# A change to a kernel

A Trainium2 kernel in raw Bass. Each change is traced through the code before it is run; then its result is given, and at the end why.

## The inputs

From the reference program:

~~~python
kernel_name = 'mk_adaln_ffn_d2_seqx_r8_3b3c16'
~~~

The reference program's inputs, by name, type and shape:

~~~text
x: float32 [32, 32, 256]
itok_B_0_7: int32 [32]
L0_cond_weights: float32 [8, 32, 32]
L0_ffn_Wr: float32 [8, 256]
L0_ffn_Wg: float32 [8, 176, 256]
L0_ffn_Wu: float32 [8, 176, 256]
L0_ffn_Wd: float32 [8, 256, 176]
L1_cond_Wg: float32 [256, 1024]
L1_cond_Wu: float32 [256, 1024]
L1_cond_Wd: float32 [1024, 256]
L1_cond_Ag: float32 [8, 256, 16]
L1_cond_Bg: float32 [8, 16, 1024]
L1_cond_Au: float32 [8, 256, 16]
L1_cond_Bu: float32 [8, 16, 1024]
L1_cond_Ad: float32 [8, 1024, 16]
L1_cond_Bd: float32 [8, 16, 256]
L1_ffn_router_w: float32 [16, 256]
L1_ffn_w_gate: float32 [16, 256, 176]
L1_ffn_w_up: float32 [16, 256, 176]
L1_ffn_w_down: float32 [16, 176, 256]
L1_ffn_sh_gate: float32 [256, 704]
L1_ffn_sh_up: float32 [256, 704]
L1_ffn_sh_down: float32 [704, 256]
L1_ffn_sh_gate_w: float32 [256, 1]
~~~

## The kernel

This version passes the check below. Parts that the changes do not touch are left out, as marked.

~~~python
from contextlib import ExitStack
import numpy as np
import concourse.bass as bass
from concourse import mybir
F32 = mybir.dt.float32
F32R = mybir.dt.float32r
BF16 = mybir.dt.bfloat16
I32 = mybir.dt.int32
U32 = mybir.dt.uint32
ALU = mybir.AluOpType
ACT = mybir.ActivationFunctionType
AX_X = mybir.AxisListType.X
P = 128
H = 256
KH = H // P
B, S = 32, 32
N = B * S
NT = N // P
HALF = N // 2
BG = P // S
# ... lines 21 to 26 left out
CAP = max(1, int(1.25 * (N * 2 / E0)))
E1, K1 = 16, 4
# ... lines 29 to 35 left out
SLOT_TILES = N * K1 // P + E1 - 1
RING = 4
AHEAD = RING + 2
HALF_I = I_EXP // 2
GU_N = 2 * I_EXP
SLOT_COLS = SLOT_TILES + SLOT_TILES % 2
VALUES = 3
# ... lines 43 to 46 left out
WMAX = max(WIDTH.values())
# ... lines 48 to 51 left out
SM_SPLIT = SM_BD + H
SM_R0 = 0
SM_R1 = SM_R0 + KH * E0
R_N = SM_R1 + KH * LOGIT1
WD_CUTS = (0, NT * ROUTE_N // (2 * H), -(-NT * (2 * ROUTE_N + SLOT_COLS) // (2 * H)), E1)
WD_EXPERTS = ((WD_CUTS[2], WD_CUTS[3]), (WD_CUTS[0], WD_CUTS[1]), (WD_CUTS[1], WD_CUTS[2]))
CS_ID, CS_TRI, CS_N = 0, P, 2 * P
CI_IOTA, CI_BLK, CI_AD = 0, E1, E1 + BG
CI_N = CI_AD + 4
CT_LT, CT_THR = 0, E1 * E1
# ... lines 62 to 68 stand in the diff
W1_SPLITS = E1 // SPLIT_EXP
def build(nc, d):
    with ExitStack() as ctx:
        def sb(name, shape, dt=F32):
            return ctx.enter_context(nc.sbuf_tensor(name, shape, dt))
        def sem(name):
            return ctx.enter_context(nc.semaphore(name))
        cst = sb("cst", [P, CS_N])
        cst0 = sb("cst0", [P, CI_N])
        idx_i = sb("idx_i", [P, B], I32)
# ... lines 79 to 81 left out
        cst1 = sb("cst1", [P, CT_N])
        def sb_under(name, shape, dt):
            with nc.sbuf_tensor(name, shape, dt) as store:
# ... lines 85 to 87 left out
        w1_gu1 = sb("w1_gu1", [P, E1 * GU_N])
        oh_val_store = sb_under("oh_val_store", [P, 2 * NT * ROUTE_N], F32R)
        w1_dn = sb("w1_dn", [P, E1 * 2 * H])
        def carve(store, sizes):
            at, parts_of = 0, []
            for n in sizes:
                parts_of.append(store[:, at:at + n])
                at += n
            return parts_of
        comb_b0, comb_b1, combT, small = carve(w1_raw, [N, N, N, SM_SPLIT])
        wsel8, wblk, *prod = carve(w1_gu1, [NT * S * SUBJ, NT * P] + [HALF] * 4)
        wsel8 = wsel8.rearrange("p (t d j) -> p t d j", t=NT, d=S)
        wblk = wblk.rearrange("p (t b d) -> p t b d", t=NT, b=BG)
        comb_b = [comb_b0, comb_b1]
# ... lines 102 to 108 stand in the diff
        la_hi, la_lo = (v.rearrange("p (j n) -> p j n", j=2) for v in (la_hi, la_lo))
        routers = sb("routers", [P, R_N])
        wsub = sb("wsub", [P, SUBJ, S])
        xT = sb("xT", [P, KH, N])
        oh_row_store = sb_under("oh_row_store", [P, 2 * NT * P], F32R)
        act_f = sb("act_f", [P, KH, N])
        act_hi = sb("act_hi", [P, KH, N], F32R)
        act_lo = sb("act_lo", [P, KH, N], F32R)
        idx_ti = sb("idx_ti", [P, NT], I32)
# ... lines 118 to 131 left out
        r_oh = sb("r_oh", [P, K1, NT, E1])
        r_ohb = sb("r_ohb", [P, K0, NT, E0], BF16)
        r_kept = sb("r_kept", [P, K1, NT, E1])
# ... lines 135 to 137 left out
        sg_b = sb("sg_b", [P, N])
# ... lines 139 to 145 left out
        slot = sb("slot", [P, NT, E1])
        slot_k = sb("slot_k", [P, K1, NT])
        slot_i = sb("slot_i", [P, K1, NT], I32)
        tile_i = sb("tile_i", [P, K1, NT], I32)
        row_i = sb("row_i", [P, K1, NT], I32)
        tile_k = sb("tile_k", [P, K1, NT])
        row_k = sb("row_k", [P, K1, NT])
        own_cmp = sb("own_cmp", [1, SLOT_TILES, E1])
        own_f = sb("own_f", [1, SLOT_TILES])
# ... lines 155 to 160 stand in the diff
        values = sb("values", [P, NT, K1, VALUES])
        get = [sb(f"get{i}", [P, 1], U32) for i in range(RING)]
        put = [sb(f"put{i}", [P, 1], U32) for i in range(RING)]
        w_raw = [sb(f"w_raw{i}", [P, WMAX]) for i in range(2)]
        w_hi = [sb(f"w_hi{i}", [P, WMAX], F32R) for i in range(2)]
        w_lo = [sb(f"w_lo{i}", [P, WMAX], F32R) for i in range(2)]
        silu = [sb(f"silu{i}", [P, HALF]) for i in range(2)]
        hid = [sb(f"hid{i}", [P, HALF]) for i in range(2)]
        hid_hi = [sb(f"hid_hi{i}", [P, HALF], F32R) for i in range(2)]
        hid_lo = [sb(f"hid_lo{i}", [P, HALF], F32R) for i in range(2)]
        oh_row = [v.rearrange("p (t r) -> p t r", t=NT) for v in carve(oh_row_store, [NT * P] * 2)]
        oh_val = [v.rearrange("p (t c) -> p t c", t=NT) for v in carve(oh_val_store, [NT * ROUTE_N] * 2)]
        oh_tile = oh_tile.rearrange("p (t c) -> p t c", t=NT)
        wide = slice(WIDTH[SH], WIDTH[SH] + H)
        xg = [w_raw[0][:, wide], w_raw[1][:, wide]] + carve(sb("xg", [P, 2 * H]), [H] * 2)
        xgT_hi = [sb(f"xgT_hi{i}", [P, P], F32R) for i in range(2)]
        xgT_lo = [sb(f"xgT_lo{i}", [P, P], F32R) for i in range(2)]
        xgT_1 = [sb(f"xgT_1{i}", [P, P]) for i in range(2)]
        t_silu = [silu[i][:, 0:I_EXP] for i in range(2)]
        t_hid = [hid[i][:, 0:I_EXP] for i in range(2)]
# ... lines 181 to 186 stand in the diff
        GU = [[bank(f"gu{s}{j}") for j in range(2)] for s in range(2)]
        HA = GU[1]
        logit_ps, rank_ps, combT_ps = GU[1][0], Y[0][1], Y[1]
        ROUTE, turn_ps = GU[1]
        at = np.cumsum([0, NT * LOGIT1, NT * E1, E1, ROUTE_N])
        logit1_ps, rank1_ps, count_ps, slot_ps = (ROUTE[:, a:b] for a, b in zip(at[:-1].tolist(), at[1:].tolist()))
        xgT_ps = [GU[1][1][:, i * H:(i + 1) * H] for i in range(2)]
        gu_ps = [GU[0][i][:, 0:GU_N] for i in range(2)]
        hidT_ps = [GU[1][0][0:HALF_I, i * H:(i + 1) * H] for i in range(2)]
        out_ps = [Y[0][i][:, 0:H] for i in range(2)]
        s_in = {k: sem("in_" + k) for k in ("cst", "idx", "small", "wsub", "xtok0", "xtok1", "xT", "cst0", "cst1", "routers", "idx_t")}
# ... lines 198 to 211 stand in the diff
        t_xh, t_xl = sem("tile_turned_hi"), sem("tile_turned_lo")
# ... lines 213 to 219 stand in the diff
        s_wg, s_w = sem("w_gate_up_split"), sem("w_split")
        s_small = sem("small_split")
        s_g, s_u, s_d = sem("gate_done"), sem("up_done"), sem("down_done")
        s_silu, s_prod, s_h = sem("silu_done"), sem("prod_done"), sem("hid_done")
        s_hh, s_hl = sem("hid_hi_done"), sem("hid_lo_done")
        s_chain = sem("dve_chain")
        s_soh, s_ws8 = sem("subjects_ready"), sem("half_selected")
        s_blk, s_xc = sem("wblk_ready"), sem("cond0_done")
# ... lines 228 to 238 left out
        def half(s):
            return slice(s * HALF, (s + 1) * HALF)
# ... lines 241 to 243 left out
        def run_tiles(eng, step):
            body = (SLOT_TILES - RING - AHEAD) // RING
            for i in range(RING):
                step(i, i)
            with eng.Fori(0, body) as r:
                for j in range(RING):
                    step(RING + j + RING * r, j)
            for i in range(RING + RING * body, SLOT_TILES):
                step(i, i % RING)
        def gu_cols(st):
            return slice(0, 2 * KIN[st] * P)
        def split_cols(q):
            return slice(q * SPLIT_EXP * GU_N, (q + 1) * SPLIT_EXP * GU_N)
        def dn_cols(st):
            return slice(2 * KIN[st] * P, WIDTH[st])
        def select_subject(eng, t):
            dim = [P, t.stop - t.start, S, SUBJ]
            return eng.tensor_tensor(wsel8[:, t], wsub[:].rearrange("p s d -> p d s").unsqueeze(1).broadcast_to(dim),
                                     subj_oh[:, t].unsqueeze(2).broadcast_to(dim), ALU.mult)
        def rows(tail):
            return slice(SH_TAIL if tail else 0, P)
        def tile(i):
            return bass.ds(i, 1)
        def isa(i, lo):
            return not isinstance(i, int) or i >= lo
# ... lines 269 to 283 left out
        def _(sp):
# ... lines 285 to 289 left out
            def raw(st, c, par):
                wait_pos(sp, s_w, c - 1)
                sp.dma_start(w_raw[par][:, 0:WIDTH[st]], d["w"][st][bass.ds(c - C0[st], 1)]
# ... lines 293 to 296 left out
            def combs(st, c, par):
                wait_pos(sp, s_h, 2 * c - 2)
                sp.dma_start(comb_b[par][:],
                             d["scr"][bass.ds((c - C0[st]) * (P // GRP), P // GRP)]
                             .unsqueeze(1).broadcast_to([P // GRP, GRP, N])).then_inc(s_comb[par], 16)
            raw_first(L0)
            sp.dma_start(idx_i[:], d["idx"].broadcast_to([P, B])).then_inc(s_in["idx"], 16)
# ... lines 304 to 308 left out
            sp.dma_start(xT[:], d["xT"]).then_inc(s_in["xT"], 16)
            sp.wait_ge(s_cmbS, 1)
            for c in range(2):
                for e in range(E0):
                    a, b = (min(max(r - c * P, 0), P) for r in (e * I_EXP, (e + 1) * I_EXP))
                    if a < b:
                        sp.dma_start(comb_b[c][a:b], combT[e:e + 1, :].unsqueeze(1).broadcast_to([1, b - a, N])
                                     ).then_inc(s_comb[c], 16)
            sp.dma_start(d["scr"].rearrange("(e g) n -> e g n", g=GPE),
                         combT[0:E0, :].unsqueeze(1).broadcast_to([E0, GPE, N])).then_inc(s_scr, 16)
            sp.wait_ge(s_scr, 16)
            def l0_chunk(c, par):
                combs(L0, c, par)
                raw(L0, c + 2, par)
            run_chunks(sp, L0, 2, NC[L0] - 2, l0_chunk)
# ... lines 324 to 331 stand in the diff
                n = W1_EXP * GU_N
                for j, w in enumerate((w1_raw, w1_gu1)):
                    sp.dma_start(w[:, bass.ds(k * n, n)], d["w1_gu"][:, bass.ds(j * E1 * GU_N + k * n, n)]
                                 ).then_inc(s_w1, 16)
            def cond_chunk(c, par):
                raw(COND, c, par)
                w1_piece(c - C0[COND])
            for k in range(2):
# ... lines 340 to 349 left out
            def w1_dn_piece(k):
                w = slice(*(e * 2 * H for e in WD_EXPERTS[k]))
                sp.dma_start(w1_dn[0:HALF_I, w], d["w1_dn"][:, w]).then_inc(s_w1d, 16)
            w1_dn_piece(0)
            sp.wait_ge(s_sgt, 1)
            sp.dma_start(d["sg"].rearrange("(t p) -> t p", p=P), sgT[:]).then_inc(s_sg, 16)
            sp.wait_ge(s_sg, 16)
            sp.dma_start(sg_b[:], d["sg"].unsqueeze(0).broadcast_to([P, N])).then_inc(s_sgb, 16)
            for c in range(C0[SH] + 5, C0[SH] + NC[SH]):
                raw(SH, c, c % 2)
            sp.wait_ge(s_slot, K1 - 1)
            w1_dn_piece(1)
            sp.wait_ge(s_slot, K1)
# ... lines 363 to 377 stand in the diff
            def low(st, c, par):
                for rounded, split, w in ((s_whi, s_wg, gu_cols(st)), (s_whd, s_w, dn_cols(st))):
                    pool.wait_ge(rounded, c + 1)
                    nc.gpsimd.tensor_tensor(w_lo[par][:, w], w_raw[par][:, w], w_hi[par][:, w].bitcast(F32),
                                            ALU.subtract).then_inc(split, 1)
            low(L0, 0, 0)
            low(L0, 1, 1)
            pool.wait_ge(s_in["small"], 16)
# ... lines 386 to 398 left out
                for q in (2 * k - 3, 2 * k - 2):
                    if 0 <= q < W1_SPLITS:
                        w1_low(q)
            def hold(sem_of, v):
                pool.wait_ge(sem_of, v)
                pool.sem_inc(s_held, 1)
            def gather(i, j):
                hold(t_get, i + 1)
# ... lines 407 to 436 stand in the diff
            def round_gate_up(st, c, par):
                act.wait_ge(s_raw[par], 8 * (c - par) + 16)
                wait_pos(act, s_d if st == COND else s_u, 2 * c - 2)
                w = gu_cols(st)
                A.activation(w_hi[par][:, w], w_raw[par][:, w], ACT.Copy).then_inc(s_whi, 1)
            def round_down(st, c, par):
                wait_pos(act, s_d, 2 * c - 2)
                w = dn_cols(st)
# ... lines 445 to 492 left out
            for s in range(2):
                for m in range(KH):
                    act.wait_ge(s_x1, s * KH + m + 1)
                    A.activation(act_hi[:, m, half(s)], xT[:, m, half(s)], ACT.Copy).then_inc(s_acth, 1)
            for s in range(2):
                for j in range(2):
                    act.wait_ge(s_lam, 2 * s + j + 1)
                    A.activation(la_hi[:, j, half(s)], la[:, j, half(s)], ACT.Copy).then_inc(s_lah, 1)
            chunk_of(COND)(C0[COND], C0[COND] % 2)
            units(COND, 1)
            for s in range(2):
                act.wait_ge(s_lam, 4 + s + 1)
                A.activation(la_hi[:, 0, half(s)], la[:, 0, half(s)], ACT.Copy).then_inc(s_lah, 1)
# ... lines 506 to 518 left out
            def turned_in(i, par):
                act.wait_ge(t_xT, i + 1)
                if isa(i, 2):
# ... lines 522 to 529 left out
            for n in range(2 * NC[SH]):
# ... lines 531 to 541 left out
                elif n <= 4:
                    turned(n - 1)
                elif n == 5:
# ... lines 545 to 548 left out
            def step(i, j):
                par = j % 2
                act.wait_ge(t_gu, i + 1)
                if isa(i, 2):
                    act.wait_ge(t_hd, i - 1)
                A.activation(t_silu[par], gu_ps[par][:, 0:I_EXP], ACT.Silu).then_inc(t_act, 1)
                if below(i, SLOT_TILES - 1):
                    turned_in(i + 1, 1 - par)
                if isinstance(i, int) and 1 <= i < 3:
                    act.wait_ge(s_bt, i)
                    for b in range(2):
                        t = (i - 1) * NT // 2 + 2 * b
                        A.activation(base[:, t:t + 2].rearrange("p t h -> p (t h)"), Y[b][i - 1][:],
                                     ACT.Copy).then_inc(s_bc, 1)
            run_tiles(act, step)
        @block.vector
        def _(dve):
            count = [0]
            def chain(ins):
                count[0] += 1
                ins.then_inc(s_chain, 1)
                dve.wait_ge(s_chain, count[0])
# ... lines 571 to 573 left out
            chain(V.tensor_copy(idx_t[:], idx_ti[:]))
            dve.wait_ge(s_in["cst0"], 16)
            V.tensor_tensor(subj_oh[:], cst0[:, CI_IOTA:CI_IOTA + SUBJ].unsqueeze(1).broadcast_to([P, NT, SUBJ]),
                            idx_t[:].unsqueeze(2).broadcast_to([P, NT, SUBJ]), ALU.is_equal).then_inc(s_soh, 1)
            dve.wait_ge(s_soh, 1)
            dve.wait_ge(s_in["wsub"], 16)
            for q in range(4):
                t = slice(q * NT // 4, (q + 1) * NT // 4)
                if q < 2:
                    chain(select_subject(V, t))
                else:
                    dve.wait_ge(s_ws8, 1)
                chain(V.reduce_sum(wsel[:, t], wsel8[:, t], axis=AX_X))
                dim = [P, NT // 4, BG, S]
                V.tensor_tensor(wblk[:, t], wsel[:, t].unsqueeze(2).broadcast_to(dim),
                                blkm.unsqueeze(1).unsqueeze(3).broadcast_to(dim), ALU.mult).then_inc(s_blk, 1)
            dve.wait_ge(s_in["idx"], 16)
            chain(V.tensor_copy(idx_f[:], idx_i[:]))
            V.tensor_scalar(lmask[:], idx_f[:], cst0[:, CI_AD:CI_AD + 1], None, ALU.is_equal).then_inc(s_cb16, 1)
# ... lines 593 to 595 left out
            def act_low(base, src):
                for s in range(2):
                    for m in range(KH):
                        dve.wait_ge(s_acth, base + s * KH + m + 1)
                        V.tensor_tensor(act_lo[:, m, half(s)], src(m, s), act_hi[:, m, half(s)].bitcast(F32),
                                        ALU.subtract).then_inc(s_actl, 1)
            def shift(lg, ne):
                chain(V.reduce_max(r_max[:], lg, axis=AX_X))
                return V.tensor_tensor(r_lg[:, :, 0:ne], lg, r_max[:].unsqueeze(2).broadcast_to([P, NT, ne]),
                                       ALU.subtract)
            def softmax(ne, j):
                dve.wait_ge(s_exp, j)
                chain(V.reduce_sum(r_sum[:], r_ex[:, :, 0:ne], axis=AX_X))
                chain(V.reciprocal(r_rec[:], r_sum[:]))
                chain(V.tensor_tensor(r_gate[:, :, 0:ne], r_ex[:, :, 0:ne],
                                      r_rec[:].unsqueeze(2).broadcast_to([P, NT, ne]), ALU.mult))
            def top(ne, between=None):
                for t in range(NT):
                    ins = V.max(r_top[:, t, :], r_gate[:, t, 0:ne])
                chain(ins)
# ... lines 616 to 619 left out
                chain(ins)
                chain(V.tensor_copy(r_idf[:], r_idx[:]))
            def onehot(out, ne, k):
                iota = cst0[:, CI_IOTA:CI_IOTA + ne].unsqueeze(1).broadcast_to([P, NT, ne])
                return V.tensor_tensor(out[:, k, :, 0:ne], iota,
                                       r_idf[:, :, k].unsqueeze(2).broadcast_to([P, NT, ne]), ALU.is_equal)
# ... lines 626 to 630 left out
            def product(st, n, s, out, tail=False):
# ... lines 632 to 634 left out
                V.tensor_tensor(out[rows(tail)], silu[s][rows(tail)], up[rows(tail)], ALU.mult).then_inc(s_prod, 1)
            def weigh(st, c, par, s, src):
                dve.wait_ge(s_prod, 2 * c + s + 1)
                dve.wait_ge(s_comb[par], 8 * (c - par) + COMB0[par])
                V.tensor_tensor(hid[s][:], src[:], comb_b[par][:, half(s)], ALU.mult).then_inc(s_h, 1)
# ... lines 640 to 663 left out
            for k in range(K0):
                ins = V.scalar_tensor_tensor(out=r_kept[:, k, :, 0:E0], in0=rank[:, k], scalar=float(CAP),
                                             in1=r_ohb[:, k], op0=ALU.is_le, op1=ALU.mult)
            chain(ins)
            for k in range(K0):
                ins = V.tensor_tensor(r_oh[:, k, :, 0:E0], r_kept[:, k, :, 0:E0],
                                      r_top[:, :, k].unsqueeze(2).broadcast_to([P, NT, E0]), ALU.mult)
            chain(ins)
            V.tensor_tensor(comb[:, :, 0:E0], r_oh[:, 0, :, 0:E0], r_oh[:, 1, :, 0:E0], ALU.add).then_inc(s_cmb, 1)
# ... lines 673 to 684 left out
                hid_low(2 + s, s)
            units(L0, 2)
            dve.wait_ge(s_in["xT"], 16)
            for s in range(2):
                dve.wait_ge(s_d, 2 * C0[COND] - 1 + s)
                for m in range(KH):
                    V.tensor_tensor(xT[:, m, half(s)], xT[:, m, half(s)], Y[m][s][:], ALU.add).then_inc(s_x1, 1)
                for m in range(KH):
# ... lines 693 to 699 stand in the diff
                V.tensor_tensor(la[:, j, half(s)].rearrange("p (b t) -> p b t", t=S),
                                ps[:].rearrange("p (b t) -> p b t", t=S), mask, ALU.mult).then_inc(s_lam, 1)
            def lora_low(j, s, done):
                dve.wait_ge(s_lah, done)
                V.tensor_tensor(la_lo[:, j, half(s)], la[:, j, half(s)], la_hi[:, j, half(s)].bitcast(F32),
                                ALU.subtract).then_inc(s_lal, 1)
            for s in range(2):
                for j in range(2):
# ... lines 708 to 722 left out
            chain(V.tensor_copy(r_logit[:], logit1_ps.rearrange("p (t e) -> p t e", t=NT)))
            V.tensor_scalar(r_lg[:, :, E1], r_logit[:, :, E1], -1.0, None, ALU.mult).then_inc(s_lgc, 1)
# ... lines 725 to 729 left out
            for k in range(K1):
                ins = onehot(r_oh, E1, k)
            chain(ins)
            V.tensor_tensor(r_kept[:, 0], r_oh[:, 0], r_oh[:, 1], ALU.add)
            V.reduce_sum(r_sum[:], r_top[:, :, 0:K1], axis=AX_X)
            chain(V.tensor_tensor(r_kept[:, 1], r_oh[:, 2], r_oh[:, 3], ALU.add))
            V.tensor_tensor(multi[:], r_kept[:, 0], r_kept[:, 1], ALU.add).then_inc(s_oh, 1)
            V.tensor_scalar(r_max[:], r_ex[:, :, E1], 1.0, None, ALU.add)
            chain(V.tensor_scalar(r_sum[:], r_sum[:], 1e-9, None, ALU.max))
            V.reciprocal(sg[:], r_max[:]).then_inc(s_cmb, 1)
            chain(V.reciprocal(r_rec[:], r_sum[:]))
            chain(V.tensor_tensor(r_top[:, :, 0:K1], r_top[:, :, 0:K1],
# ... lines 742 to 748 stand in the diff
            dve.wait_ge(s_in["cst1"], 16)
            dve.wait_ge(s_rank, 2)
            dim = [P, E1, NT]
            chain(V.tensor_tensor(r_thr[:], count_ps.unsqueeze(2).broadcast_to(dim),
                                  cst1[:, CT_THR:CT_THR + NT].unsqueeze(1).broadcast_to(dim), ALU.is_gt))
            chain(V.reduce_sum(tiles[:], r_thr[:], axis=AX_X))
            chain(V.tensor_tensor(r_cmp[:], tiles[:].unsqueeze(1).broadcast_to([P, E1, E1]),
                                  cst1[:, CT_LT:CT_LT + E1 * E1].rearrange("p (e f) -> p e f", e=E1), ALU.mult))
            chain(V.reduce_sum(ahead[:], r_cmp[:], axis=AX_X))
            V.tensor_tensor(upto[:], ahead[:], tiles[:], ALU.add)
            chain(V.tensor_scalar(first[:], ahead[:], float(P), -1.0, ALU.mult, ALU.add))
            chain(V.tensor_tensor(slot[:], rank1_ps.rearrange("p (t e) -> p t e", t=NT),
                                  first[:].unsqueeze(1).broadcast_to([P, NT, E1]), ALU.add))
            product(SH, 2 * c + 4, 0, hid[0])
            chain(V.tensor_tensor(r_kept[:].rearrange("p k t e -> p k (t e)"), r_oh[:].rearrange("p k t e -> p k (t e)"),
                                  slot[:].rearrange("p t e -> p (t e)").unsqueeze(1).broadcast_to([P, K1, NT * E1]),
                                  ALU.mult))
            hid_low(2 * c + 4, 0)
            chain(V.reduce_sum(slot_k[:], r_kept[:], axis=AX_X))
            chain(V.tensor_copy(slot_i[:], slot_k[:]))
            shift_by = P.bit_length() - 1
            V.tensor_scalar(tile_i[:], slot_i[:], shift_by, None, ALU.arith_shift_right)
            chain(V.tensor_scalar(row_i[:], slot_i[:], P - 1, None, ALU.bitwise_and))
            V.tensor_copy(tile_k[:], tile_i[:])
            chain(V.tensor_copy(row_k[:], row_i[:]))
            dim = [1, SLOT_TILES, E1]
            V.tensor_tensor(own_cmp[:], cst1[0:1, CT_TILE:CT_TILE + SLOT_TILES].unsqueeze(2).broadcast_to(dim),
                            upto[0:1, :].unsqueeze(1).broadcast_to(dim), ALU.is_ge).then_inc(s_own, 1)
            def slot_rows(k):
                if k >= 2:
                    dve.wait_ge(s_slot, k - 1)
                V.tensor_tensor(oh_row[k % 2], cst1[:, CT_ROW:CT_ROW + P].unsqueeze(1).broadcast_to([P, NT, P]),
                                row_k[:, k].unsqueeze(2).broadcast_to([P, NT, P]), ALU.is_equal)
            def slot_values(k):
                dim = [P, NT, SLOT_COLS]
                chain(V.tensor_tensor(oh_tile, cst1[:, CT_TILE:CT_TILE + SLOT_COLS].unsqueeze(1).broadcast_to(dim),
                                      tile_k[:, k].unsqueeze(2).broadcast_to(dim), ALU.is_equal))
                dim = [P, NT, VALUES, SLOT_COLS]
                V.tensor_tensor(oh_val[k % 2].rearrange("p t (v c) -> p t v c", v=VALUES),
                                oh_tile.unsqueeze(2).broadcast_to(dim),
                                values[:, :, k].unsqueeze(3).broadcast_to(dim), ALU.mult).then_inc(s_ohs, 1)
            n = 2 * c + 5
            for k in range(K1):
# ... lines 792 to 795 left out
            product(SH, n + K1, 1, hid[1])
            dve.wait_ge(s_own, 1)
            chain(V.reduce_sum(own_f[:], own_cmp[:], axis=AX_X))
            V.tensor_scalar(own[:], own_f[:], float(E1 - 1), None, ALU.min).then_inc(s_ids, 1)
            hid_low(n + K1, 1)
            def tokens(i, j):
                if isa(i, RING):
                    dve.wait_ge(t_xT, i - RING + 1)
# ... lines 804 to 814 stand in the diff
                dve.wait_ge(t_xTs, i + 1)
                V.tensor_tensor(xgT_lo[par][:], xgT_ps[par][:, 0:P], xgT_hi[par][:].bitcast(F32),
                                ALU.subtract).then_inc(t_xl, 1)
            c = C0[SH] + NC[SH] - 1
            product(SH, 2 * c, 0, hid[0], tail=True)
            hid_low(2 * c, 0, tail=True)
            product(SH, 2 * c + 1, 1, hid[1], tail=True)
            turned_low(0, 0)
            hid_low(2 * c + 1, 1, tail=True)
            gated = [base[:, s * NT // 2:(s + 1) * NT // 2].rearrange("p t h -> p (t h)")
                     .rearrange("p (m n) -> p m n", m=KH) for s in range(2)]
            def gate_shared(s):
                dve.wait_ge(s_sgb, 16)
                dve.wait_ge(s_d, 2 * (C0[SH] + NC[SH]) - 1 + s)
                for m in range(KH):
                    V.tensor_tensor(gated[s][:, m], Y[m][s][:], sg_b[:, half(s)], ALU.mult).then_inc(s_gated, 1)
            def add_x1(s):
                dve.wait_ge(s_gated, KH * (s + 1))
                for m in range(KH):
                    V.tensor_tensor(xT[:, m, half(s)], xT[:, m, half(s)], gated[s][:, m], ALU.add).then_inc(s_res, 1)
            gate_shared(0)
            def hidden(i, par):
                dve.wait_ge(t_act, i + 1)
                if isa(i, 2):
                    dve.wait_ge(t_hT, i - 1)
                V.tensor_tensor(t_hid[par], t_silu[par], gu_ps[par][:, I_EXP:GU_N], ALU.mult).then_inc(t_hd, 1)
# ... lines 841 to 847 stand in the diff
                dve.wait_ge(t_hT, SLOT_TILES if not below(i, SLOT_TILES - 2) else i + 1)
                if isa(i, 2):
                    dve.wait_ge(t_dn, i - 1)
                V.tensor_copy(t_hidT[par][:].rearrange("p k n -> p (k n)"), hidT_ps[par]).then_inc(t_hTs, 1)
            def step(i, j):
                hidden(i, j % 2)
                if below(i, SLOT_TILES - 1):
                    turned_low(i + 1, 1 - j % 2)
# ... lines 856 to 859 left out
                if isa(i, 1):
                    turned_hidden(i - 1, 1 - j % 2)
                if isa(i, 2):
                    output(i - 2, (j - 2) % RING)
                if below(i, SLOT_TILES - RING):
                    tokens(i + RING, j)
            run_tiles(dve, step)
            last = SLOT_TILES - 1
# ... lines 868 to 873 stand in the diff
            def mm3(out, w, x, start, stop):
                T.matmul(out, w[0], x[0], start=start, stop=False)
                T.matmul(out, w[0], x[1], start=False, stop=False)
                return T.matmul(out, w[1], x[0], start=False, stop=stop)
            def parts(t, *ix):
                return tuple(a[ix] for a in t)
            ACTV, SMALL, LA = (act_hi, act_lo), (small_hi, small_lo), (la_hi, la_lo)
            A = slice(None)
            for s in range(2):
                pe.wait_ge(s_in[f"xtok{s}"], 16)
                for t in range(s * NT // 2, (s + 1) * NT // 2):
                    pe.wait_ge(s_blk, t // 2 + 1)
                    for m in range(KH):
                        last = T.matmul(Y[m][s][:, (t % 4) * P:(t % 4 + 1) * P], x_tok[:, t, m * P:(m + 1) * P],
                                        wblk[:, t].rearrange("p b d -> p (b d)"), start=True, stop=True)
                last.then_inc(s_xc, 1)
            def logits(ps, done, off, ne):
                pe.wait_ge(s_in["routers"], 16)
                for t in range(NT):
                    if t % 4 == 0:
                        pe.wait_ge(s_actf, done + (t // 4 + 1) * KH)
                    for k in range(KH):
                        last = T.matmul(ps[:, t * ne:(t + 1) * ne], act_f[:, k, t * P:(t + 1) * P],
# ... lines 897 to 899 left out
            def comb_transposed():
                pe.wait_ge(s_cmb, 1)
                for t in range(NT):
                    ins = T.transpose(combT_ps[t // 4][0:E0, (t % 4) * P:(t % 4 + 1) * P], comb[:, t], eye)
                    if t % 4 == 3:
                        ins.then_inc(s_cmbT, 1)
            def ranks():
# ... lines 907 to 910 left out
                T.matmul(rank_ps[:, 0:total], tri[:], oh, start=True, stop=False)
                for b in range(1, K0 * NT):
                    last = T.matmul(rank_ps[:, b * E0:total], ones[:], oh[:, 0:total - b * E0], start=False,
                                    stop=b == K0 * NT - 1)
                last.then_inc(s_rank, 1)
            def gate_up(st, c, par, s, lora=False, between=None, tail=False):
# ... lines 917 to 923 left out
                if tail:
                    for k in range(K):
                        last = mm3(GU[0][s][:], parts((w_hi[par], w_lo[par]), A, slice(k * P, (k + 1) * P)),
# ... lines 927 to 929 left out
                for j, done in ((0, s_g), (1, s_u)):
                    if j and between:
                        between()
                    for k in range(K):
# ... lines 934 to 937 left out
                        last = mm3(pair(st, n, s)[j][:], parts((w_hi[par], w_lo[par]), A, slice(off, off + P)),
                                   x, k == 0, k == K - 1)
                    last.then_inc(done, 1)
            def down(st, c, par, s, start=False, stop=False, tail=False):
# ... lines 942 to 947 left out
                for m in order:
# ... lines 949 to 952 left out
                    last = mm3((Y[m][s] if m < KH else HA[s])[:], parts((w_hi[par], w_lo[par]), rows(tail), slice(off, off + P)),
# ... lines 954 to 991 left out
            for s in range(2):
                for j in range(2):
                    for k in range(KH):
# ... lines 995 to 997 left out
                        last = mm3(Y[j][s][:], parts(SMALL, A, slice(off, off + P)), parts(ACTV, A, k, half(s)),
# ... lines 999 to 1007 left out
            for s in range(2):
                pe.wait_ge(s_lal, 4 + s + 1)
                for m in range(KH):
                    off = SM_BD + m * P
                    last = mm3(Y[m][s][:], parts(SMALL, A, slice(off, off + P)), parts(LA, A, 0, half(s)), False, True)
                last.then_inc(s_bd, 1)
            def ranks1():
# ... lines 1015 to 1017 left out
                T.matmul(rank1_ps, tri[:], oh, start=True, stop=False)
                for b in range(1, NT):
                    T.matmul(rank1_ps[:, b * E1:total], ones[:], oh[:, 0:total - b * E1], start=False,
                             stop=b == NT - 1)
                for b in range(NT):
                    last = T.matmul(count_ps, ones[:], oh[:, b * E1:(b + 1) * E1], start=b == 0, stop=b == NT - 1)
                last.then_inc(s_rank, 1)
            def turn_gate():
                pe.wait_ge(s_cmb, 2)
                pe.wait_ge(s_x2c, 4)
                T.transpose(turn_ps[0:NT, 0:P], sg[:], eye).then_inc(s_sgp, 1)
            def slots(k):
                pe.wait_ge(s_ohs, k + 1)
                for t in range(NT):
                    last = T.matmul(slot_ps, oh_row[k % 2][:, t], oh_val[k % 2][:, t], start=k == 0 and t == 0,
                                    stop=k == K1 - 1 and t == NT - 1)
                last.then_inc(s_slot, 1)
            def turn_x2(b):
                if b:
                    pe.wait_ge(s_x2c, b)
                for t in range(2 * b, 2 * b + 2):
                    for m in range(KH):
                        last = T.transpose(turn_ps[:, (t % 2) * H + m * P:(t % 2) * H + (m + 1) * P],
                                           act_f[:, m, t * P:(t + 1) * P], eye)
                last.then_inc(s_x2t, 1)
            def turn_in(i, j):
                par = j % 2
                pe.wait_ge(t_in[j], 4 * (i - j) + 16)
                if isa(i, 2):
                    pe.wait_ge(t_xTs, i - 1)
                    pe.wait_ge(t_xl, i - 1)
                for k in range(KH):
                    last = T.transpose(xgT_ps[par][:, k * P:(k + 1) * P], xg[j][:, k * P:(k + 1) * P], eye)
# ... lines 1051 to 1081 left out
            def tile_gate_up(i, par, e):
                pe.wait_ge(t_xh, i + 1)
                if isa(i, 2):
                    pe.wait_ge(t_hd, i - 1)
                w_hi, w_lo = (w[:, bass.ds(e * GU_N, GU_N)] for w in (w1_hi, w1_lo))
                T.matmul(gu_ps[par], xgT_hi[par][:], w_hi, start=True, stop=False)
                T.matmul(gu_ps[par], xgT_hi[par][:], w_lo, start=False, stop=False)
                pe.wait_ge(t_xTs, i + 1)
                T.matmul(gu_ps[par], xgT_1[par][:], w1_gu1[:, bass.ds(e * GU_N, GU_N)], start=False, stop=False)
                pe.wait_ge(t_xl, i + 1)
                T.matmul(gu_ps[par], xgT_lo[par][:], w_hi, start=False, stop=True).then_inc(t_gu, 1)
            def turn_hidden(i, par):
                pe.wait_ge(t_hd, i + 1)
                if isa(i, 2):
                    pe.wait_ge(t_hTs, i - 1)
                for k in range(2):
                    last = T.transpose(hidT_ps[par][:, k * P:(k + 1) * P], t_hid[par][:, k * HALF_I:(k + 1) * HALF_I], eye)
                last.then_inc(t_hT, 1)
            def tile_down(i, par, e):
                pe.wait_ge(t_hTs, i + 1)
                if isa(i, 2):
                    pe.wait_ge(t_put, i - 1)
                for k in range(2):
                    last = T.matmul(out_ps[par], t_hidT[par][:, k], w1_dn[0:HALF_I, bass.ds((e * 2 + k) * H, H)],
# ... lines 1106 to 1109 left out
            def turn_base(s):
                pe.wait_ge(s_res, KH * (s + 1))
                for t in range(4):
                    for m in range(KH):
                        last = T.transpose(Y[t // 2][s][:, (t % 2) * H + m * P:(t % 2) * H + (m + 1) * P],
                                           xT[:, m, (4 * s + t) * P:(4 * s + t + 1) * P], eye)
                last.then_inc(s_bt, 1)
            def step(i, j, e, first=False, more=True):
# ... lines 1118 to 1122 left out
                if not first and below(i, SLOT_TILES - 1):
                    turn_in(i + 1, (j + 1) % RING)
                if isinstance(i, int) and 1 <= i < 3:
                    turn_base(i - 1)
                if isa(i, 2):
                    if isinstance(i, int) and i == 2:
                        pe.wait_ge(s_w1d, 16 * len(WD_EXPERTS))
                    if isinstance(i, int) and i < 4:
                        pe.wait_ge(s_bc, KH * (i - 1))
                    tile_down(i - 2, par, e[0])
                if isa(i, 1):
# ... lines 1134 to 1143 left out
            body = 2 * RING
            loops = (SLOT_TILES - RING - 1) // body
            end = RING + body * loops
            held = [pe.alloc_register(f"held_expert{k}") for k in range(3)]
            def hold(e):
                for reg, v in zip(held, e):
                    pe.reg_mov(reg, v)
            def take():
                return [pe.snap(reg, min_val=0, max_val=E1 - 1) for reg in held]
            for i in range(RING):
                e = step(i, i, e, first=i == 0)
            hold(e)
            with pe.Fori(0, loops) as r:
                e = take()
                for j in range(body):
                    e = step(RING + j + body * r, j % RING, e)
                hold(e)
            e = take()
            for i in range(end, SLOT_TILES):
                e = step(i, i % RING, e, more=i < SLOT_TILES - 1)
            last = SLOT_TILES - 1
# ... lines 1165 to 1167 left out
def chunks(gate, up, down):
    k, i = gate.shape
    n = i // P
    def cols(w):
        return w.reshape(k // P, P, n, P).transpose(2, 1, 0, 3).reshape(n, P, k)
    return np.ascontiguousarray(np.concatenate([cols(gate), cols(up), down.reshape(n, P, -1)], axis=2))
def on_partitions(w):
    return w.reshape(KH, P, -1).transpose(1, 0, 2)
def kernel(**inputs):
    import concourse.bacc as bacc
    from concourse.bass_utils import run_bass_kernel_spmd as run
    a = {k: np.asarray(v) for k, v in inputs.items()}
    x = a["x"].reshape(N, H)
    flat = lambda w: w.transpose(1, 0, 2).reshape(w.shape[1], -1)
    w0 = chunks(a["L0_ffn_Wg"].reshape(-1, H).T, a["L0_ffn_Wu"].reshape(-1, H).T,
                a["L0_ffn_Wd"].transpose(0, 2, 1).reshape(-1, H))
    lo_b = lambda w: w.reshape(SUBJ * RANK, -1)
    wc = chunks(np.concatenate([a["L1_cond_Wg"], lo_b(a["L1_cond_Bg"])]),
                np.concatenate([a["L1_cond_Wu"], lo_b(a["L1_cond_Bu"])]),
                np.concatenate([a["L1_cond_Wd"], flat(a["L1_cond_Ad"])], axis=1))
# ... lines 1188 to 1190 left out
    rest = np.zeros((1, P, WIDTH[SH]), np.float32)
    rest[0, :, 0:KH * P] = on_partitions(np.concatenate([sh[0][:, full:], sh[1][:, full:]], axis=1)).reshape(P, -1)
    rest[0, P - SH_TAIL:, 2 * KH * P:] = sh[2][full:]
    ws = np.concatenate([ws, rest])
    w1_gu = np.concatenate([a["L1_ffn_w_gate"], a["L1_ffn_w_up"]], axis=2)
    w1_gu = w1_gu.reshape(E1, KH, P, GU_N).transpose(2, 1, 0, 3).reshape(P, -1)
    w1_dn = a["L1_ffn_w_down"].reshape(E1, 2, HALF_I, H).transpose(2, 0, 1, 3).reshape(HALF_I, -1)
    la = np.stack([on_partitions(flat(a["L1_cond_Ag"])), on_partitions(flat(a["L1_cond_Au"]))], axis=2)
    small = np.concatenate([
        la.reshape(P, -1), lo_b(a["L1_cond_Bd"])], axis=1)
    routers = np.concatenate([
        on_partitions(a["L0_ffn_Wr"].T).reshape(P, -1),
        on_partitions(np.concatenate([a["L1_ffn_router_w"].T, a["L1_ffn_sh_gate_w"], np.zeros((H, 1), np.float32)],
                                     axis=1)).reshape(P, -1)], axis=1)
    cst = np.zeros((P, CS_N), np.float32)
    cst[:, CS_ID:CS_ID + P] = np.eye(P)
    cst[:, CS_TRI:CS_TRI + P] = np.triu(np.ones((P, P)))
    cst0 = np.zeros((P, CI_N), np.float32)
    cst0[:, CI_IOTA:CI_IOTA + E1] = np.arange(E1)
    cst0[np.arange(P), CI_BLK + np.arange(P) // S] = 1
    cst0[:, CI_AD] = np.arange(P) // RANK
    cst1 = np.zeros((P, CT_N), np.float32)
    cst1[:, CT_LT:CT_LT + E1 * E1] = np.tril(np.ones((E1, E1)), -1).reshape(-1)
# ... lines 1214 to 1220 stand in the diff
        "wsub": np.tile(a["L0_cond_weights"].transpose(1, 0, 2), (BG, 1, 1)),
        "x_tok": x.reshape(NT, P, H).transpose(1, 0, 2), "xT": on_partitions(x.T), "w0": w0, "wc": wc,
        "ws": ws,
    }
    arrays = {k: np.ascontiguousarray(v) for k, v in arrays.items()}
    nc = bacc.Bacc("TRN2", target_bir_lowering=False, num_devices=1)
    d = {k: nc.dram_tensor("in_" + k, v.shape, mybir.dt.from_np(v.dtype), kind="ExternalInput").ap()
         for k, v in arrays.items()}
    d["w"] = {L0: d["w0"], COND: d["wc"], SH: d["ws"]}
# ... lines 1230 to 1236 stand in the diff
    return r.results[0]["out"].reshape(B, S, H)
~~~

## The check

Each version is built for the chip and then run in the instruction-level simulator with its race detector on. The run must end, and the outputs must be finite and agree with the reference within bounds. A version can fail by a data race, a semaphore race, a deadlock, NaN or inf, wrong values, a read of memory that it has not written, or a refusal by the build. The simulator fills memory that was never written with NaN and refuses most reads of bytes that still belong to an earlier tile.

## Change 1, to the kernel above

~~~diff
--- before.py
+++ after.py
@@ -62,7 +62,8 @@
 CT_ROW = CT_THR + NT
 CT_TILE = CT_ROW + P
 CT_TOK = CT_TILE + SLOT_COLS
-CT_N = CT_TOK + NT
+CT_DUMP = CT_TOK + NT * K1
+CT_N = CT_DUMP + SLOT_TILES
 W1_PIECES = NC[COND]
 W1_EXP = E1 // W1_PIECES
 SPLIT_EXP = 2
@@ -102,7 +103,6 @@
         x_tok, la = carve(w1_dn[:, WD_CUTS[2] * 2 * H:], [NT * H, 2 * N])
         _, oh_tile = carve(w1_dn, [2 * NT * ROUTE_N, NT * SLOT_COLS])
         x_tok = x_tok.rearrange("p (t h) -> p t h", t=NT)
-        zeros = la
         la = la.rearrange("p (j n) -> p j n", j=2)
         w1_hi = sb("w1_hi", [P, E1 * GU_N], F32R)
         la_hi, la_lo, small_hi, small_lo = carve(w1_hi, [2 * N] * 2 + [SM_SPLIT] * 2)
@@ -155,6 +155,7 @@
         own = sb("own", [1, SLOT_TILES], I32)
         empty = sb("empty", [P, SLOT_TILES])
         get_f = sb("get_f", [P, SLOT_TILES])
+        get_i = sb("get_i", [P, SLOT_TILES], I32)
         put_f = sb("put_f", [P, SLOT_TILES])
         slot_w = sb("slot_w", [P, SLOT_TILES])
         weight_hi = sb("weight_hi", [P, NT, K1], F32R)
@@ -181,6 +182,8 @@
         t_hidT = [sb(f"t_hidT{i}", [HALF_I, 2, P]) for i in range(2)]
         t_out = [w_raw[i // 2][:, (i % 2) * H:(i % 2 + 1) * H] for i in range(RING)]
         base = act_f[:].rearrange("p k n -> p (k n)").rearrange("p (t h) -> p t h", t=NT)
+        y_all = xT[:].rearrange("p k n -> p (k n)").rearrange("p (t h) -> p t h", t=NT)
+        y_in = carve(w1_gu1, [K1 * H] * 5) + carve(w1_dn, [K1 * H] * 3)
         def bank(name):
             return ctx.enter_context(nc.psum_tensor(name, [P, 512], F32))
         Y = [[bank(f"y{m}{s}") for s in range(2)] for m in range(KH)]
@@ -198,14 +201,13 @@
         s_raw = [sem(f"raw_landed{i}") for i in range(2)]
         s_comb = [sem(f"comb_landed{i}") for i in range(2)]
         s_scr = sem("scratch_written")
-        s_zero, s_yb = sem("zeros_ready"), sem("y_b_zeroed")
         s_w1, s_w1d = sem("w1_gate_up_landed"), sem("w1_down_landed")
         s_w1h, s_w1l = sem("w1_hi_ready"), sem("w1_lo_ready")
         s_x2t, s_x2c, s_x2 = sem("x2_turned"), sem("x2_in_sbuf"), sem("x2_in_dram")
         s_ohs, s_slot, s_ids = sem("slot_onehots"), sem("slots_done"), sem("ids_ready")
         s_sgp, s_sgt = sem("sg_turned"), sem("sg_turned_sbuf")
         s_sg, s_sgb = sem("sg_in_dram"), sem("sg_spread")
-        s_bt, s_bc, s_base = sem("base_turned"), sem("base_in_sbuf"), sem("base_in_out")
+        s_bt, s_bc = sem("base_turned"), sem("base_in_sbuf")
         t_get = sem("get_ready")
         t_in = [sem(f"tile_landed{i}") for i in range(RING)]
         t_xT, t_xTs = sem("tile_turned"), sem("tile_turned_sbuf")
@@ -213,7 +215,8 @@
         t_gu, t_act, t_hd = sem("tile_gate_up"), sem("tile_silu"), sem("tile_hid")
         t_hT, t_hTs = sem("tile_hid_turned"), sem("tile_hid_sbuf")
         t_dn, t_put = sem("tile_down"), sem("tile_out_ready")
-        s_acc = [sem("y_b_added"), sem("out_added")]
+        s_y = [sem(f"choice_rows_written{j}") for j in range(RING)]
+        s_fin, s_red, s_fadd = [sem(f"choices_landed{t}") for t in range(NT)], sem("choices_summed"), sem("residual_added")
         s_held = sem("pool_held")
         s_out = sem("out_written")
         s_whi, s_whd = sem("w_hi_ready"), sem("w_hi_down_ready")
@@ -324,8 +327,6 @@
             for c in range(NC[L0] - 2, NC[L0]):
                 combs(L0, c, c % 2)
             sp.dma_start(cst1[:], d["cst1"]).then_inc(s_in["cst1"], 16)
-            sp.wait_ge(s_zero, 1)
-            sp.dma_start(d["y_b"].rearrange("(p t) h -> p (t h)", p=P), zeros).then_inc(s_yb, 16)
             raw_first(COND)
             sp.wait_ge(s_h, 2 * NC[L0])
             def w1_piece(k):
@@ -363,15 +364,17 @@
             for j in range(2):
                 sp.wait_ge(t_in[j], 16)
             w1_dn_piece(2)
-            out_tok = d["out"].rearrange("(t p) h -> p t h", p=P)
-            for s in range(2):
-                t = slice(s * NT // 2, (s + 1) * NT // 2)
-                sp.wait_ge(s_bc, KH * (s + 1))
-                sp.dma_start(out_tok[:, t], base[:, t]).then_inc(s_base, 16)
-            sp.wait_ge(s_out, 16)
+            for j in range(RING):
+                sp.wait_ge(s_y[j], 16 * len(range(j, SLOT_TILES, RING)))
+            for t in range(NT):
+                sp.dma_start(y_in[t], d["y_k"][t * P * K1:(t + 1) * P * K1].rearrange("(p k) h -> p (k h)", k=K1)
+                             ).then_inc(s_fin[t], 16)
+            for t in range(NT):
+                sp.wait_ge(s_fadd, t + 1)
+                sp.dma_start(d["out"][t * P:(t + 1) * P], base[:, t]).then_inc(s_out, 16)
+            sp.wait_ge(s_out, 16 * NT)
         @block.gpsimd
         def _(pool):
-            nc.gpsimd.memset(zeros, 0.0).then_inc(s_zero, 1)
             pool.wait_ge(s_in["wsub"], 16)
             pool.wait_ge(s_soh, 1)
             select_subject(nc.gpsimd, slice(NT // 2, NT)).then_inc(s_ws8, 1)
@@ -407,30 +410,17 @@
                 nc.gpsimd.indirect_dma_start(xg[j], None, d["x2"], bass.IndirectOffsetOnAxis(ap=get[j][:], axis=0)
                                              ).then_inc(t_in[j], 16)
             def scatter(i, j):
-                par = j % 2
                 hold(t_put, i + 1)
-                if isa(i, 2):
-                    hold(s_acc[par], 8 * (i - par))
-                elif i == 1:
-                    pool.wait_ge(s_base, 32)
-                nc.gpsimd.indirect_dma_start((d["y_b"], d["out"])[par],
-                                             bass.IndirectOffsetOnAxis(ap=put[j][:], axis=0), t_out[j], None,
-                                             bounds_check=N - 1, oob_is_err=False, compute_op=ALU.add
-                                             ).then_inc(s_acc[par], 16)
+                nc.gpsimd.indirect_dma_start(d["y_k"], bass.IndirectOffsetOnAxis(ap=put[j][:], axis=0), t_out[j], None
+                                             ).then_inc(s_y[j], 16)
             def step(i, j):
                 scatter(i, j)
                 if below(i, SLOT_TILES - AHEAD):
                     gather(i + AHEAD, (j + AHEAD) % RING)
-            pool.wait_ge(s_yb, 16)
             pool.wait_ge(s_x2, 16)
             for i in range(AHEAD):
                 gather(i, i % RING)
             run_tiles(pool, step)
-            pool.wait_ge(s_acc[0], 16 * ((SLOT_TILES + 1) // 2))
-            pool.wait_ge(s_acc[1], 16 * (SLOT_TILES // 2))
-            nc.gpsimd.dma_start(d["out"].rearrange("(p t) h -> p (t h)", p=P),
-                                d["y_b"].rearrange("(p t) h -> p (t h)", p=P), accum_op=ALU.add, max_dma_last_dim=NT * H * 4
-                                ).then_inc(s_out, 16)
         @block.scalar
         def _(act):
             A = nc.scalar
@@ -693,7 +683,6 @@
                     dve.wait_ge(s_acth, 4 + s * KH + m + 1)
                     V.tensor_tensor(act_lo[:, m, half(s)], xT[:, m, half(s)], act_hi[:, m, half(s)].bitcast(F32),
                                     ALU.subtract).then_inc(s_actl, 1)
-            dve.wait_ge(s_yb, 16)
             dve.wait_ge(s_cb16, 3)
             def keep_adapter(j, s, ps):
                 mask = lmask[:, s * B // 2:(s + 1) * B // 2].unsqueeze(2).broadcast_to([P, B // 2, S])
@@ -742,7 +731,7 @@
                                   r_rec[:].unsqueeze(2).broadcast_to([P, NT, K1]), ALU.mult))
             product(SH, 2 * c + 3, 1, hid[1])
             chain(V.tensor_copy(weight_hi[:], r_top[:, :, 0:K1]))
-            V.tensor_copy(values[:, :, :, 0], cst1[:, CT_TOK:CT_TOK + NT].unsqueeze(2).broadcast_to([P, NT, K1]))
+            V.tensor_copy(values[:, :, :, 0], cst1[:, CT_TOK:CT_TOK + NT * K1].rearrange("p (t k) -> p t k", t=NT))
             V.tensor_copy(values[:, :, :, 1], weight_hi[:].bitcast(F32))
             chain(V.tensor_tensor(values[:, :, :, 2], r_top[:, :, 0:K1], weight_hi[:].bitcast(F32), ALU.subtract))
             hid_low(2 * c + 3, 1)
@@ -804,11 +793,14 @@
                 V.tensor_scalar(get[j][:], get_f[:, tile(i)], 1.0, None, ALU.mult).then_inc(t_get, 1)
             dve.wait_ge(s_slot, K1)
             got = slot_ps[:, 0:SLOT_TILES]
-            chain(V.tensor_scalar(get_f[:], got, -1.0, 0.0, ALU.add, ALU.max))
+            chain(V.tensor_scalar(get_i[:], got, -1.0, 0.0, ALU.add, ALU.max))
+            chain(V.tensor_scalar(get_i[:], get_i[:], K1.bit_length() - 1, None, ALU.arith_shift_right))
+            chain(V.tensor_copy(get_f[:], get_i[:]))
             for i in range(RING):
                 tokens(i, i)
             V.tensor_copy(slot_w[:], slot_ps[:, SLOT_COLS:SLOT_COLS + SLOT_TILES])
-            chain(V.tensor_scalar(empty[:], got, 0.0, float(4 * N), ALU.is_equal, ALU.mult))
+            chain(V.scalar_tensor_tensor(out=empty[:], in0=got, scalar=0.0, in1=cst1[:, CT_DUMP:CT_DUMP + SLOT_TILES],
+                                         op0=ALU.is_equal, op1=ALU.mult))
             V.tensor_tensor(slot_w[:], slot_w[:], slot_ps[:, 2 * SLOT_COLS:2 * SLOT_COLS + SLOT_TILES], ALU.add)
             chain(V.scalar_tensor_tensor(out=put_f[:], in0=got, scalar=-1.0, in1=empty[:], op0=ALU.add, op1=ALU.add))
             def turned_low(i, par):
@@ -841,7 +833,7 @@
             def output(i, j):
                 dve.wait_ge(t_dn, i + 1)
                 if isa(i, RING):
-                    dve.wait_ge(s_acc[j % 2], 8 * (i - j % 2) - 16)
+                    dve.wait_ge(s_y[j], 4 * (i - j))
                 V.tensor_scalar(put[j][:], put_f[:, tile(i)], 1.0, None, ALU.mult)
                 V.tensor_scalar(t_out[j], out_ps[j % 2], slot_w[:, tile(i)], None, ALU.mult).then_inc(t_put, 1)
             def turned_hidden(i, par):
@@ -868,6 +860,12 @@
             turned_hidden(last, last % 2)
             output(last - 1, (last - 1) % RING)
             output(last, last % RING)
+            dve.wait_ge(s_bc, 2 * KH)
+            for t in range(NT):
+                dve.wait_ge(s_fin[t], 16)
+                V.reduce_sum(y_all[:, t], y_in[t].rearrange("p (k h) -> p h k", k=K1), axis=AX_X).then_inc(s_red, 1)
+                dve.wait_ge(s_red, t + 1)
+                V.tensor_tensor(base[:, t], base[:, t], y_all[:, t], ALU.add).then_inc(s_fadd, 1)
         @block.tensor
         def _(pe):
             T = nc.tensor
@@ -1214,7 +1212,9 @@
     cst1[:, CT_THR:CT_THR + NT] = P * np.arange(NT)
     cst1[:, CT_ROW:CT_ROW + P] = np.arange(P)
     cst1[:, CT_TILE:CT_TILE + SLOT_COLS] = np.arange(SLOT_COLS)
-    cst1[:, CT_TOK:CT_TOK + NT] = np.arange(N).reshape(NT, P).T + 1
+    choice = K1 * np.arange(N).reshape(NT, P).T[:, :, None] + np.arange(K1) + 1
+    cst1[:, CT_TOK:CT_TOK + NT * K1] = choice.reshape(P, -1)
+    cst1[:, CT_DUMP:] = N * K1 + np.arange(P)[:, None] + P * (np.arange(SLOT_TILES) % RING) + 1
     arrays = {
         "cst0": cst0, "cst1": cst1, "w1_gu": w1_gu, "w1_dn": w1_dn, "cst": cst, "idx": a["itok_B_0_7"].reshape(1, B),
         "idx_t": np.repeat(a["itok_B_0_7"].reshape(NT, BG), S, axis=1).T, "small": small, "routers": routers,
@@ -1230,7 +1230,7 @@
     d["scr"] = nc.dram_tensor("scr", (E0 * GPE, N), F32, kind="Internal").ap()
     d["sg"] = nc.dram_tensor("sg_tok", (N,), F32, kind="Internal").ap()
     d["x2"] = nc.dram_tensor("x2", (N, H), F32, kind="Internal").ap()
-    d["y_b"] = nc.dram_tensor("y_b", (N, H), F32, kind="Internal").ap()
+    d["y_k"] = nc.dram_tensor("y_k", (N * K1 + RING * P, H), F32, kind="Internal").ap()
     d["out"] = nc.dram_tensor("out", (N, H), F32, kind="ExternalOutput").ap()
     build(nc, d)
     r = run(nc, [{"in_" + k: v for k, v in arrays.items()}], core_ids=[0])
~~~

### Trace

1. Hunks in order.
- Constants: `CT_TOK` grows to NT*K1 columns, `CT_DUMP` adds SLOT_TILES, `CT_N` grows.
- `zeros`, an alias of `la`, goes.
- `get_i` [P, 47] I32 is new.
- `y_all` views `xT`; `y_in` carves five pieces of `w1_gu1` and three of `w1_dn`.
- Semaphores: `s_zero`, `s_yb`, `s_base`, `s_acc` go; `s_y[4]`, `s_fin[8]`, `s_red`, `s_fadd` come.
- SP: zero fill of `y_b` removed; the tail now loads `y_k` and stores `out`.
- Pool: memset removed, scatter becomes a plain write to `y_k`, final accumulate removed.
- DVE: `s_yb` wait removed; `values`, `get_f`, `empty` change; `output` waits `s_y[j]`; a summing tail is added.
- Host: `CT_TOK`, `CT_DUMP` contents; `y_k` of N*K1 + RING*P = 4608 rows.

2. Sizes. N=1024, NT=8, K1=4, E1=16, so SLOT_TILES = 32+15 = 47 and SLOT_COLS = 48. `cst1` grows by 24+47 columns (284 bytes a partition) and `get_i` takes 188. The growth is small and the total cannot be formed from the printed lines.

3. Do the carves fit? `y_in` wants 5*1024 = 5120 columns of `w1_gu1`. The older carve takes NT*S*SUBJ + NT*P + 4*HALF. With eight subjects (suggested by `itok_B_0_7`; the SUBJ line is left out) that is 2048+1024+2048 = 5120, and the older views need their full widths. `w1_dn` has E1*2*H = 8192 columns and gives 3072. `y_all` takes 8*256 = 2048, exactly `xT`'s 2*1024.

4. The choice numbers. Host `choice[p,t,k] = 4*(128t+p)+k+1`, range 1 to 4096, flattened t-major then k. The DVE view `"p (t k) -> p t k"` restores [P, 8, 4], matching `values[:, :, :, 0]`. Each choice has one slot, so `got` is the choice number, or 0 when empty.

5. Does the number survive the F32R one-hot matmul? Formerly the largest odd value was 1023 (10 significant bits); now it is 4095 (12 bits). `oh_val` is F32R, and weights travel as `weight_hi` plus a single remainder, a scheme in which each part carries about half of a 24-bit significand. Twelve bits would just fit. The Trainium skill does not say how many bits F32R keeps, so this stays an open risk; rounding there would send rows to wrong places.

6. Token index. `get_i = max(got-1, 0)` in int32, then shifted right by `K1.bit_length() - 1` = 3-1 = 2, then copied to `get_f`. got=4096 gives 4095 and then token 1023; got=0 gives token 0. Each step is in `chain`, so the in-place shift sees finished data. Input and output APs coincide exactly, so the two-port overlap hazard of shifted operands does not arise. The operation is the one used on `slot_i`.

7. Destination index. `empty = (got==0) * cst1[dump]`, with dump = 4096 + p + 128*(i%4) + 1; `put_f = got - 1 + empty`. A full slot yields 0..4095; an empty one yields 4096+p+128*(i%4), at most 4607 against 4608 rows. In bounds without `bounds_check`. `scalar_tensor_tensor` has `got` in PSUM and `cst1` in SBUF, only one PSUM tensor input as the PSUM page requires. Rows within one DMA are distinct.

8. Can two scatters hit one row unordered? Choice rows are unique. Dump rows of different j are disjoint. Tiles i and i+4 with the same j share dump rows: scatter(i+4) holds on `t_put` i+5, and `output(i+4, j)` first runs `dve.wait_ge(s_y[j], 4 * (i - j))`. For output(4,0) that is 16: scatter 0 has landed. For output(6,2): 16, one scatter. For output(46,2): 176 = eleven earlier scatters (2..42). Inside the loop the first call is output(2, 2), waiting for 0, harmless. At most one DMA per `s_y[j]` is in flight, so full sixteens identify it, as the skill's DMA page asks for. The same wait protects `put[j]` and `t_out[j]`.

9. Deadlock? Pool issues scatter(i), then gather(i+6), which needs tokens(i+6), issued in DVE step i+2 after output(i). That output needs scatter(i-4), already issued. The final tiles use the same counts. No cycle. `hold` is called once less per tile; no printed line waits on `s_held`.

10. Removed zero fill. `s_yb` kept `la` intact until the fill had been read; with neither memset nor fill there is no reader left, so the `keep_adapter` write needs no such wait. Pool's wait, SP's `s_zero` wait and `s_base` go with their producers.

11. `cst1` is read into `values` before the printed `dve.wait_ge(s_in["cst1"], 16)`. Did `s_yb` cover that? Its DMA was issued after `cst1` on the same queue, so it may have. Lines 708-722 and 725-729 are left out and may hold a wait. Any queue-order credit a tool gave to the fill would also come from the later `raw` loads, which reach DVE through the split weights and matmuls. The edit does not visibly weaken this.

12. SP tail. It waits `s_y[0..2]` for 192 and `s_y[3]` for 176 (12, 12, 12, 11 scatters). Those landings follow every `t_put`, which follows every `t_dn`, hence every gate-up and down matmul. So `y_in` may overwrite `w1_gu1` and `w1_dn`. Each load t reads y_k rows 512t..512t+511 as [128, 1024], row 4*(128t+p)+k, and all 4096 have been written. Each load has its own `s_fin[t]`.

13. DVE tail. `dve.wait_ge(s_bc, 2 * KH)` is 4; ACT makes two increments at each of i=1 and i=2. Those follow `s_bt`, which follows the last transposes reading `xT`, so `y_all` may overwrite `xT`. The reduce views [P, 256, 4] and gives [P, 256]. The add waits `s_red` t+1, so the reduce is visible. `base[:, t]` is token tile t, since ACT writes t=(i-1)*4+2b.

14. Output. SP waits `s_fadd` t+1, writes 128 rows from `base[:, t]`, then waits `s_out` 128, the full total of eight DMAs. Empty slots carry weight 0 and reach only dump rows, never read. A hardware limit on semaphores is 256; the net addition is nine.

15. Weighing. No certain fault is found. Remaining risks are F32R width for 12-bit numbers (wrong values), the small unseen SBUF margin, and how the detector treats overlapping scatters into one tensor. The riskiest new access is the repeated dump-row write between tiles four apart, closed by `dve.wait_ge(s_y[j], 4 * (i - j))`. The forecast is a pass.

Verdict before the run: it passes the check (chance of passing: 77 in 100).

### Result

The version passed the check. It also gave the right result on a Trainium2 chip.

## Why change 1 passed

A near version failed with a data race:

~~~text
RaceCondition: Single-core race (core 0)
WRITE(y_k) without proper synchronization with prior op WRITE(y_k) that updates choice_rows_written0 to 48, but this WRITE only waited on choice_rows_written0 >= 32. Both are SDMA packets (numbered per (queue, engine) ring, over the whole run, in the order their producers registered them): prior is packet #22 on SWDGE queue 0 (qPoolDynamic) engine 15; current is packet #26 on SWDGE queue 0 (qPoolDynamic) engine 15: same ring (engine 15), but no packet from #22 up to (not including) #26 carries DMB or WB, and a bit on the later packet itself orders nothing before it. Remedy: DMB or WB on the ea [cut]
[cut]
~~~

From that version to this one:

~~~diff
--- before.py
+++ after.py
@@ -64,5 +64,5 @@
 CT_TOK = CT_TILE + SLOT_COLS
 CT_DUMP = CT_TOK + NT * K1
-CT_N = CT_DUMP + 1
+CT_N = CT_DUMP + SLOT_TILES
 W1_PIECES = NC[COND]
 W1_EXP = E1 // W1_PIECES
@@ -800,5 +800,6 @@
                 tokens(i, i)
             V.tensor_copy(slot_w[:], slot_ps[:, SLOT_COLS:SLOT_COLS + SLOT_TILES])
-            chain(V.tensor_scalar(empty[:], got, 0.0, cst1[:, CT_DUMP:CT_DUMP + 1], ALU.is_equal, ALU.mult))
+            chain(V.scalar_tensor_tensor(out=empty[:], in0=got, scalar=0.0, in1=cst1[:, CT_DUMP:CT_DUMP + SLOT_TILES],
+                                         op0=ALU.is_equal, op1=ALU.mult))
             V.tensor_tensor(slot_w[:], slot_w[:], slot_ps[:, 2 * SLOT_COLS:2 * SLOT_COLS + SLOT_TILES], ALU.add)
             chain(V.scalar_tensor_tensor(out=put_f[:], in0=got, scalar=-1.0, in1=empty[:], op0=ALU.add, op1=ALU.add))
@@ -1214,5 +1215,5 @@
     choice = K1 * np.arange(N).reshape(NT, P).T[:, :, None] + np.arange(K1) + 1
     cst1[:, CT_TOK:CT_TOK + NT * K1] = choice.reshape(P, -1)
-    cst1[:, CT_DUMP] = N * K1 + np.arange(P) + 1
+    cst1[:, CT_DUMP:] = N * K1 + np.arange(P)[:, None] + P * (np.arange(SLOT_TILES) % RING) + 1
     arrays = {
         "cst0": cst0, "cst1": cst1, "w1_gu": w1_gu, "w1_dn": w1_dn, "cst": cst, "idx": a["itok_B_0_7"].reshape(1, B),
@@ -1230,5 +1231,5 @@
     d["sg"] = nc.dram_tensor("sg_tok", (N,), F32, kind="Internal").ap()
     d["x2"] = nc.dram_tensor("x2", (N, H), F32, kind="Internal").ap()
-    d["y_k"] = nc.dram_tensor("y_k", (N * K1 + P, H), F32, kind="Internal").ap()
+    d["y_k"] = nc.dram_tensor("y_k", (N * K1 + RING * P, H), F32, kind="Internal").ap()
     d["out"] = nc.dram_tensor("out", (N, H), F32, kind="ExternalOutput").ap()
     build(nc, d)
~~~

The place most easily broken is the dump rows. `scatter` holds only on `t_put`, so scatters of tiles with different j may be in flight together. Real choices have unique rows, but every empty slot also writes.

`P * (np.arange(SLOT_TILES) % RING)` gives each ring position its own 128 rows, 4096 to 4607 of the 4608 in `y_k`. Tiles four apart share rows, and `dve.wait_ge(s_y[j], 4 * (i - j))` orders them: tile i's `t_put` comes only after scatter i-4 has landed.

The near version had a single dump column, `N * K1 + np.arange(P) + 1`, for all tiles. Its message names a write that brings `choice_rows_written0` to 48, the third scatter on `s_y[0]`, tile 8. The later write had waited only for 32. Tile 12 would wait for 48, so the later write is likely one of tiles 9, 10 and 11; their own waits are on other semaphores. Both packets are on the same ring of engine 15, and the message says that this does not order these two writes without a barrier bit. The DMA page agrees: the completion semaphore is the order available.

In the kernel before the change, `bounds_check=N - 1` dropped empty rows and `hold(s_acc[par], 8 * (i - par))` serialised each output. What the near version does on the chip was not run; no printed line uses the values in its dump rows.

The trace in hindsight. The forecast was right. Step 8 decided it: disjoint dump rows for different j, and the `s_y[j]` wait for tiles four apart. Its numbers recount correctly (16, 16, 0, and 176 for eleven scatters).

Step 9 is false in "`hold` is called once less per tile": the removed call stood under `if isa(i, 2)`, so only tiles 2 to 46 lose one, 45 of 47. Nothing follows from it.

Step 3 took eight subjects from an input's name, and step 11 left the `cst1` landing to lines left out. The pass settles that the version fits, that numbers up to 4096 come through the F32R path well enough for the check and the chip run, and that the checker finds the `cst1` read ordered.

To carry over. When a bounds-dropped scatter becomes one that writes dummy rows, check that scatters able to be in flight together have disjoint dummy rows, and that reuse of a row waits on the earlier scatter's full completion count.
